# A change to a kernel

A Trainium2 kernel in raw Bass. Each change is traced through the code before it is run; then its result is given, and at the end why.

## The inputs

From the reference program:

~~~python
kernel_name = 'mk_macaron_d2_jaxref_r8_332c07'
~~~

The reference program's inputs, by name, type and shape:

~~~text
L0_attn_x: float32 [4, 1024, 128]
L0_attn_w_qkv: float32 [3072, 128]
L0_attn_w_out: float32 [128, 1024]
L0_attn_b_out: float32 [128]
L0_ffn_ln1_weight: float32 [128]
L0_ffn_ln1_bias: float32 [128]
L0_ffn_ln2_weight: float32 [128]
L0_ffn_ln2_bias: float32 [128]
L0_ffn_qkv_weight: float32 [192, 128]
L0_ffn_proj_weight: float32 [128, 128]
L0_ffn_router_weight: float32 [8, 128]
L0_ffn_moe_w1: float32 [8, 128, 256]
L0_ffn_moe_w2: float32 [8, 256, 128]
L1_attn_A: float32 [32, 32]
L1_attn_Bm: float32 [32, 128]
L1_attn_C: float32 [128, 32]
L1_attn_D: float32 [128, 128]
L1_attn_ln_w: float32 [128]
L1_attn_ln_b: float32 [128]
L1_attn_W1: float32 [512, 128]
L1_attn_b1: float32 [512]
L1_attn_W2: float32 [128, 512]
L1_attn_b2: float32 [128]
L1_ffn_w1: float32 [512, 128]
L1_ffn_b1: float32 [512]
L1_ffn_w2: float32 [128, 512]
L1_ffn_b2: float32 [128]
~~~

## The kernel

This version passes the check below. Parts that the changes do not touch are left out, as marked.

~~~python
import concourse.bass as bass
from concourse import mybir
from contextlib import ExitStack
F32 = mybir.dt.float32
F16 = mybir.dt.float16
U32 = mybir.dt.uint32
ALU = mybir.AluOpType
ACT = mybir.ActivationFunctionType
AX = mybir.AxisListType
NB, SEQ, D = 4, 1024, 128
GROUPS = SEQ // 128
EPS = 1e-5
# ... lines 13 to 21 left out
FC = 4
STATE = 32
def causal_moe_ffn(nc, S, tag, s_weights, weights_loaded, att, late_loads):
# ... lines 25 to 28 left out
    with ExitStack() as ctx:
# ... lines 30 to 50 left out
        after = sb("after", [128, NB, D])
# ... lines 52 to 73 left out
        def grp(t, g):
            return t[:, g, :, :]
# ... lines 76 to 84 left out
        sgn = att["big"][1][:, 8192:10240].bitcast(F32).rearrange("p (i c d) -> p i c d", i=2, c=FC)
        alpha = sb("alpha", [128, FC + 1])
# ... lines 87 to 94 left out
        with nc.Block() as block:
# ... lines 96 to 224 left out
            def _(pe):
# ... lines 226 to 290 left out
                def binarised():
                    pe.wait_ge(s_qkv, ONE + NB * GROUPS)
                    for i in range(2):
                        pe.wait_ge(s_bin, i + 1)
                        for c in range(FC):
# ... lines 296 to 333 left out
            def _(dve):
                def v_stats(g):
                    dve.wait_ge(S["x_loaded"][g], 16)
                    xg = grp(x, g)
# ... lines 338 to 343 left out
                def v_norm1(g, b):
                    dve.wait_ge(s_root, ONE + g + 1)
                    dve.wait_ge(s_turn1, ONE + g)
                    xg = grp(x, g)
# ... lines 348 to 446 left out
                def add_expert(g, b, e):
                    dve.wait_ge(s_down, ONE + EXPERTS * g + e + 1)
                    dve.wait_ge(s_add, ONE + EXPERTS * g + e)
                    xg = grp(x, g)
# ... lines 451 to 455 left out
                def residual(g):
                    xg = grp(x, g)
# ... lines 458 to 508 left out
                def binarise():
                    dve.wait_ge(*S["others_loaded"])
                    dve.tensor_reduce(alpha[:, 0:FC], b1, AX.X, ALU.add, apply_absolute_value=True)
                    dve.tensor_reduce(alpha[:, FC:FC + 1], b2, AX.XY, ALU.add, apply_absolute_value=True)
                    dve.drain()
                    dve.tensor_scalar(alpha[:, 0:FC], alpha[:, 0:FC], 1.0 / D, None, ALU.mult)
                    dve.tensor_scalar(alpha[:, FC:FC + 1], alpha[:, FC:FC + 1], 1.0 / (FC * 128), None, ALU.mult)
                    dve.drain()
                    dve.wait_ge(s_sign, 2)
                    for i, w in enumerate((b1, b2)):
                        for c in range(FC):
                            a = alpha[:, c:c + 1] if i == 0 else alpha[:, FC:FC + 1]
# ... lines 521 to 568 left out
def load_second_half(nc, ctx, A, S, load):
    load("bin1", [128, FC * D], A["bin1"])
    load("bin2", [128, FC * 128], A["bin2"])
# ... lines 572 to 575 left out
    load("mlp1", [128, FC * 128], A["mlp1"])
    load("mlp2", [128, FC * D], A["mlp2"])
    load("chunk_bias", [128, 2 * FC], A["chunk_bias"])
    load("rows", [128, 4, D], A["rows"].partition_broadcast(128))
def layouts_second_half(f):
    import numpy as np
    chunks_first = lambda w: w.reshape(FC, 128, -1).transpose(1, 0, 2).reshape(128, -1)
    return {
# ... lines 584 to 587 left out
        "chunk_bias": np.concatenate([f("L1_ffn_b1").reshape(FC, 128).T, f("L1_attn_b1").reshape(FC, 128).T], 1),
# ... lines 589 to 711 left out
def ffn_and_recurrence(nc, S, out, s_store, tag):
# ... lines 713 to 719 left out
    with ExitStack() as ctx:
# ... lines 721 to 732 left out
        after = sb("after", [128, NB, D])
# ... lines 734 to 752 left out
        h_pre = [sb(f"h_pre{c}", [128, 512]) for c in range(FC)]
        h_post = [sb(f"h_post{c}", [128, 512]) for c in range(FC)]
# ... lines 755 to 759 left out
        Z_AT = {1: (0,), 2: (1,), 3: (), 4: (), 5: (), 6: (2,), 7: (3, 4, 5, 6), 8: (7,)}
# ... lines 761 to 770 left out
        BIAS = {"a": 0, "r": FC, "z": 0}
# ... lines 772 to 788 left out
        def grp(g):
            return x[:, g, :, :]
        USE = {}
        EARLY = 4
        for g in range(-1, GROUPS + 1):
            e, r, a = ("e", g + 2), ("r", g - 1), ("a", g + 1)
            order = [("e", g + 1, range(EARLY if g + 1 in SOON else 0, CHUNKS))]
            if g == -1:
                order += [e + ((0, 1),), a + (range(FC),), e + ((2, 3),)]
            elif g == LATE:
                order += [(k, of, range(FC)) for k, of in (("z", 3), r, ("z", 4), ("z", 5), ("z", 6))]
            else:
                order += [r + (range(FC),), a + (range(FC),)]
                order += [("z", of, range(FC)) for of in Z_AT.get(g, ())]
                if g + 2 in SOON:
                    order += [e + (range(EARLY),)]
            for k, of, chunks in order:
                if 0 <= of < GROUPS:
                    for c in chunks:
# ... lines 808 to 830 left out
        with nc.Block() as block:
# ... lines 832 to 884 left out
            def _(pe):
# ... lines 886 to 904 left out
                def spend(ns):
                    if dense[0]:
                        return
                    spent[0] += ns
                    credit[0] += ns
                    if credit[0] >= quota[0] and scanned[0] < limit[0]:
                        step(quota[0] >= 360.0)
                        credit[0] = min(credit[0] - quota[0], quota[0])
                def hold(ns):
                    credit[0] -= ns
                def pause(n, stirred=False):
                    for _ in range(min(n, limit[0] - scanned[0])):
                        step(False)
                        if stirred:
                            stir(1, scan[1])
                limit, dense, spent = [0], [False], [0.0]
                def need(*key):
                    needed.setdefault(key, scanned[0])
                def turn_tiles(src, signal, bank, key):
                    for s in range(NB):
                        ins = nc.tensor.transpose(bank[:, s * 128:(s + 1) * 128], src[:, s, :], ident[:, :])
                        if s == NB - 1:
                            ins.then_inc(signal, 1)
                            issued[key] = scanned[0]
                        spend(150)
                def p_turn1(g):
                    pe.wait_ge(s_xn1, ONE + g + 1)
                    pe.wait_ge(s_qkv, ONE + NB * g)
                    turn_tiles(xn1, s_turn1, front, ("turn1", g))
                def p_qkv(g, s):
                    if s == 0:
                        need("turn1", g)
                        pe.wait_ge(s_ln1T, ONE + g + 1)
                    else:
                        need("qkv", g, s - 1)
                    pe.wait_ge(s_qkv, ONE + NB * g + s)
                    nc.tensor.matmul(front[:, 0:QKV], ln1T[:, s * 128:(s + 1) * 128], wqkv[:, :],
                                     start=True, stop=True).then_inc(s_q, 1)
                    issued["qkv", g, s] = scanned[0]
                    spend(680)
                def p_turn2(g, h):
                    pe.wait_ge(s_heads, ONE + g + 1)
                    pe.wait_ge(s_gshift, ONE + g)
                    if g == 0:
                        pe.wait_ge(s_qkv, ONE + 2 * NB)
                    if h >= 0:
                        pe.wait_ge(s_nT["r"], ONE + h + 1)
                    turn_tiles(pvs[:, 0:NB, :], s_turn2, turn, ("turn2", g))
                def p_proj(g):
                    need("turn2", g)
                    pe.wait_ge(s_headsT, ONE + g + 1)
                    for s in range(NB):
                        ins = nc.tensor.matmul(turn[:, s * 128:(s + 1) * 128], headsT[:, s * 128:(s + 1) * 128],
                                               wproj[:, :], start=True, stop=True)
                        if s == NB - 1:
                            ins.then_inc(s_proj, 1)
                        spend(245)
                def p_turn3(g):
                    pe.wait_ge(s_xn2, ONE + g + 1)
                    turn_tiles(xn2, s_turn3, turn, ("turn3", g))
                def p_router(g, s):
                    if s == 0:
                        need("turn3", g)
                        pe.wait_ge(s_x2T, ONE + g + 1)
                    ins = nc.tensor.matmul(turn[:, s * EXPERTS:(s + 1) * EXPERTS],
                                           x2T[g % 2][:, s * 128:(s + 1) * 128], wrouter[:, :],
                                           start=True, stop=True)
                    if s == NB - 1:
                        ins.then_inc(s_logit, 1)
                def up_product(k, g, c, weights, rhs):
                    u = USE[k, g, c]
                    if u >= 2:
                        need("h", u - 2, 0)
                        need("h", u - 2, 1)
                        pe.wait_ge(s_h, ONE + 2 * (u - 1))
                    for j in range(2):
                        half = slice(256 * j, 256 * (j + 1))
                        ins = nc.tensor.matmul(up[u % 2][:, half], weights, rhs[:, half],
                                               start=(j == 0), stop=True, skip_group_check=True)
                        if j == 1:
# ... lines 985 to 992 stand in the diff
                def e_down(g, e, routed=None):
                    u = USE["e", g, 2 * e + 1]
                    pe.wait_ge(s_add, ONE + EXPERTS * g + max(e - 1, 0))
                    if e == 1 and g >= 2:
                        pe.wait_ge(s_x["r"], ONE + g - 2)
                        pe.wait_ge(s_x["z"], ONE + z_before(g - 1))
                    for s in range(NB):
                        if s % 2 == 0:
                            need("h", u - 1, s // 2)
                            need("h", u, s // 2)
                            pe.wait_ge(s_h, ONE + 2 * u + s // 2 + 1)
                        for c in (2 * e, 2 * e + 1):
                            ins = nc.tensor.matmul(down[e % 2][:, s * 128:(s + 1) * 128],
                                                   hT[c % H_RING][:, s * 128:(s + 1) * 128],
                                                   w2[:, c * 128:(c + 1) * 128],
                                                   start=(c % 2 == 0), stop=(c % 2 == 1))
                            if s == NB - 1 and c == 2 * e + 1:
                                ins.then_inc(s_expert, 1)
                            spend(245)
                        if routed is not None:
                            p_router(routed, s)
                def p_turn(k, g):
                    pe.wait_ge(s_xn[k], ONE + g + 1)
                    turn_tiles(xn[k][g % 2], s_turn[k], turn_of(k, g), ("turn", k, g))
                def p_up(k, g, chunks=range(FC)):
                    pe.wait_ge(s_nT[k], ONE + g + 1)
                    for c in chunks:
                        up_product(k, g, c, W1[k][:, c * 128:(c + 1) * 128], nT[k][g % 2])
                def p_down(k, g, chunks):
                    for c in chunks:
                        u = USE[k, g, c]
                        if k == "r" and c == 0:
                            pe.wait_ge(s_add, ONE + EXPERTS * min(g + 3, GROUPS))
                            pe.wait_ge(s_x["z"], ONE + z_before(g + 1) - (g == GROUPS - 1))
                        if k == "z" and c == 0:
                            if odd(k, g):
                                pe.wait_ge(s_x["z"], ONE + FREE[g])
                            else:
                                pe.wait_ge(s_x["r"], ONE + r_before(g))
                        for s in range(NB):
                            if s % 2 == 0:
                                need("h", u, s // 2)
                                pe.wait_ge(s_h, ONE + 2 * u + s // 2 + 1)
                            ins = nc.tensor.matmul(misc(k, g)[:, s * 128:(s + 1) * 128],
                                                   hidden(k, g)[c][:, s * 128:(s + 1) * 128],
                                                   W2[k][:, c * 128:(c + 1) * 128], start=(c == 0 and s == 0),
                                                   stop=(c == FC - 1), skip_group_check=True)
                            if c == FC - 1 and s == NB - 1:
                                ins.then_inc(s_down[k], 1)
                            spend(245)
                def p_input(g):
                    pe.wait_ge(s_nT["p"], ONE + g + 1)
                    if g == 0:
                        pe.wait_ge(s_wide, ONE + 1)
                    nc.tensor.matmul(scan[g % 2][:, :], wideB[:, :], nT["p"][g % 2][:, :], start=True,
                                     stop=False, skip_group_check=True)
                    spend(900)
                def p_mix(g):
                    pe.wait_ge(s_tanh, ONE + 128 * (g + 1))
                    pe.wait_ge(s_gshift, ONE + min(g + 3, GROUPS))
                    for s in range(NB):
                        part = slice(128 * s, 128 * (s + 1))
                        nc.tensor.matmul(turn[:, part], state[g % 2][:, part], wideC[:, :],
                                         start=True, stop=False)
                        spend(200)
                        ins = nc.tensor.matmul(turn[:, part], nT["p"][g % 2][:, part], rnnD[:, :],
                                               start=False, stop=True)
                        if s == NB - 1:
                            ins.then_inc(s_out, 1)
                        spend(245)
                def experts(g, h):
                    back, ahead = g + 1 < GROUPS, g + 2 < GROUPS
                    dense[0] = True
                    if g not in SOON:
                        e_up(g, 0)
                    if ahead and g > 0:
                        p_turn1(g + 2)
                    if h >= 0:
                        p_mix(h)
                    if g not in SOON:
                        e_up(g, 1)
                    dense[0] = False
                    e_down(g, 0)
                    if g == 0:
                        p_turn1(g + 2)
                    for e in range(1, EXPERTS - 1):
                        e_up(g, e + 1)
                        if e <= 3 and ahead:
                            p_qkv(g + 2, e - 1)
                        if e == 5 and back:
                            p_turn3(g + 1)
                        e_down(g, e, g + 1 if e == 6 and back else None)
                        if e == 1 and h >= 0:
                            p_turn("r", h)
                        if e == 2 and back:
                            p_turn2(g + 1, h)
                        if e == 3 and ahead:
                            p_qkv(g + 2, 3)
                        if e == 3 and back:
                            p_proj(g + 1)
                    issued["exp", g + 2] = issued["gexp", g + 1] = scanned[0] - 2
                    needed["exp", g + 2] = needed["gexp", g + 1] = scanned[0]
                def second(G, h):
                    pre, post, later = G < GROUPS, h >= 0, Z_AT.get(G - 1, ())
                    if post:
                        if G + 1 < GROUPS:
                            hold(1400)
                        p_up("r", h, (0, 1))
                        hold(900)
                    if pre:
                        e_down(G, EXPERTS - 1)
                    if post:
                        p_up("r", h, (2, 3))
                        p_down("r", h, (0, 1, 2) if later else (0, 1))
                    else:
                        pause(10, G == 1)
                    if G == 0:
                        e_up(1, 0)
                        stir(10, scan[1])
                    if pre:
                        p_turn("a", G)
                    if G == 0:
                        stir(3, scan[1])
                    if post:
                        p_down("r", h, (3,) if later else (2,))
                    else:
                        pause(3, G == 1)
                    if pre:
                        p_up("a", G)
                        p_down("a", G, (0, 1))
                    else:
                        pause(10, G == 1)
                    for of in later:
                        if not pre:
                            stir(9, scan[0])
                            pe.wait_ge(s_sstats["z"], ONE + GROUPS)
                            stir(5, scan[0])
                        p_turn("z", of)
                        if not pre:
                            stir(3, scan[0])
                    if pre:
                        p_down("a", G, (2, 3))
                    else:
                        pause(3, G == 1)
                    for of in later:
# ... lines 1138 to 1146 stand in the diff
                        e_up(1, 1)
                        stir(10, scan[1])
                    if pre:
                        p_turn("p", G)
                    if G == 0:
                        stir(3, scan[1])
# ... lines 1153 to 1159 stand in the diff
                        p_input(G)
                def last_scanned(h, later):
                    dense[0] = True
                    p_turn("z", later[0])
# ... lines 1164 to 1171 stand in the diff
                    p_down("r", h, range(FC))
                    p_turn("z", later[2])
                    p_down("z", later[1], range(FC))
                    p_up("z", later[2])
                    p_turn("z", later[3])
                    p_down("z", later[2], range(FC))
                    p_up("z", later[3])
                    p_down("z", later[3], range(FC))
                def prologue():
                    p_turn2(0, -1)
                    stir(3, scan[1])
                    p_proj(0)
                    stir(10, scan[1])
                    pe.wait_ge(s_stats2, ONE + 1)
                    stir(6, scan[1])
                    p_turn3(0)
                    stir(3, scan[1])
                    for s in range(NB):
                        p_router(0, s)
                prologue()
                for g in range(-1, GROUPS + 1):
                    G, h = g + 1, g - 1
                    limit[0] = 128 * min(max(g + 1, 0), GROUPS)
                    credit[0] = 0.0
                    quota[0] = QUOTA[g]
                    if G < GROUPS:
                        experts(G, h)
                    elif h >= 0 and g != LATE:
                        p_mix(h)
                        stir(8, scan[0])
                        pe.wait_ge(s_sstats["r"], ONE + GROUPS)
                        stir(5, scan[0])
                        p_turn("r", h)
                        stir(3, scan[0])
                    if g == LATE:
                        last_scanned(h, Z_AT[LATE])
                    else:
                        second(G, h)
                    if DBG: print('BODY', g, 'spent', spent[0], 'left', limit[0] - scanned[0])
                    spent[0] = 0.0
                    pause(128)
            @block.scalar
            def _(act):
                done, limit = [0], [0]
                def tanhs(n):
                    while done[0] < n:
                        m = done[0]
                        g, t = divmod(m, 128)
                        b = g % 2
                        if t == 0 and g >= 2:
                            act.wait_ge(s_out, ONE + g - 1)
                        at = lambda tile: tile.rearrange("p (s t) -> p s t", t=128)[:, :, t]
                        act.wait_ge(s_step, ONE + m + 1)
                        nc.scalar.activation(at(state[b][0:STATE, :]), at(scan[b][0:STATE, :]),
                                             ACT.Tanh).then_inc(s_tanh, 1)
                        done[0] += 1
                def between(*key):
                    n = max(issued.get(key, 0) + 1, done[0] + 1)
                    tanhs(min(n, needed.get(key, n), limit[0]))
                    if DBG: print('ACT', key, 'issued', issued.get(key), 'needed', needed.get(key), 'slot', done[0])
                def halves(key, place):
                    for j in range(2):
                        if j == 0 or done[0] < needed.get(key, done[0]):
                            between(*key)
                        place(j, slice(256 * j, 256 * (j + 1)))
                def a_ln1T(g):
                    key = ("turn1", g)
                    between(*key)
                    act.wait_ge(s_turn1, ONE + g + 1)
                    act.wait_ge(s_q, ONE + NB * g)
                    nc.scalar.activation(ln1T[:, 0:256], front[:, 0:256], ACT.Identity, bias=lnb1[:, :],
                                         scale=lnw1[:, :])
                    between(*key)
                    nc.scalar.activation(ln1T[:, 256:512], front[:, 256:512], ACT.Identity, bias=lnb1[:, :],
                                         scale=lnw1[:, :]).then_inc(s_ln1T, 1)
                def a_qkv(g, s):
                    between("qkv", g, s)
                    if s == 0:
                        act.wait_ge(s_heads, ONE + max(g - 1, 0))
                    act.wait_ge(s_q, ONE + NB * g + s + 1)
# ... lines 1252 to 1288 left out
                def gelus(k, g):
                    for c in range(FC):
# ... lines 1291 to 1355 left out
            def _(dve):
# ... lines 1357 to 1409 left out
                def add_expert(g, e):
                    dve.wait_ge(s_expert, ONE + EXPERTS * g + e + 1)
                    dve.wait_ge(s_add, ONE + EXPERTS * g + e)
                    xg = grp(g)
# ... lines 1414 to 1418 left out
                def residual(g):
                    xg = grp(g)
                    dve.scalar_tensor_tensor(xg, after[:, :, :], 0.5, xg, ALU.mult, ALU.add)
                    dve.drain()
                def n_stats(k, g, src):
                    dve.drain()
                    for s in range(NB):
                        dve.bn_stats(sstats[k][:, s, :], src[:, s, :])
                    dve.drain()
                    for s in range(NB):
                        last = dve.bn_aggr(smv[k][:, s, :], sstats[k][:, s, :])
                    last.then_inc(s_sstats[k], 1)
                def n_norm(k, g, src):
                    dve.wait_ge(s_sroot[k], ONE + g + 1)
                    dve.wait_ge(s_turn[k], ONE + g)
                    for s in range(NB):
                        last = dve.tensor_scalar(xn[k][g % 2][:, s, :], src[:, s, :], smv[k][:, s, 0:1],
                                                 root[k][:, 1, s:s + 1], ALU.subtract, ALU.mult)
                    last.then_inc(s_xn[k], 1)
                def n_T(k, g):
                    dve.wait_ge(s_turn[k], ONE + g + 1)
                    if k in ("a", "r", "z") and g > 0:
                        dve.wait_ge(s_up, ONE + USE[k, g - 1, FC - 1] + 1)
                    if k == "r":
                        dve.tensor_scalar(nT[k][g % 2][:, :], turn_of(k, g)[:, :], S["lnw_rnn"], S["lnb_rnn"],
                                          ALU.mult, ALU.add).then_inc(s_nT[k], 1)
                    else:
                        dve.tensor_copy(nT[k][g % 2][:, :], turn_of(k, g)[:, :]).then_inc(s_nT[k], 1)
                def update_bin(k, g):
                    dve.wait_ge(s_down[k], ONE + g + 1)
                    dve.scalar_tensor_tensor(resid[:, :, :], misc(k, g)[:, :].rearrange("p (s d) -> p s d", d=D), 0.5,
                                             rows[:, 3, :].unsqueeze(1).broadcast_to([128, NB, D]), ALU.mult, ALU.add)
                    dve.drain()
                    dve.tensor_tensor(grp(g), grp(g), resid[:, :, :], ALU.add).then_inc(s_x[k], 1)
                def v_mix(g):
                    dve.wait_ge(s_out, ONE + g + 1)
                    dve.tensor_tensor(mixed[:, :, :], turn[:, :].rearrange("p (s d) -> p s d", d=D),
                                      xn["p"][g % 2][:, :, :], ALU.add)
                    n_stats("r", g, mixed)
                def v_resid(g):
                    y = xn["r"][0]
                    dve.drain()
                    dve.tensor_tensor(resid[:, :, :], y[:, :, :],
                                      rows[:, 0, :].unsqueeze(1).broadcast_to([128, NB, D]), ALU.mult)
                    dve.drain()
                    dve.tensor_tensor(resid[:, :, :], resid[:, :, :],
                                      rows[:, 1, :].unsqueeze(1).broadcast_to([128, NB, D]), ALU.add)
                    dve.drain()
                    dve.tensor_tensor(grp(g), grp(g), resid[:, :, :], ALU.add)
                    dve.drain()
                def update_mlp(g):
                    dve.wait_ge(s_down["r"], ONE + g + 1)
                    dve.tensor_tensor(grp(g), misc("r", g)[:, :].rearrange("p (s d) -> p s d", d=D), grp(g),
                                      ALU.add).then_inc(s_x["r"], 1)
                def experts(g, h):
                    back, ahead = g + 1 < GROUPS, g + 2 < GROUPS
                    for e in range(EXPERTS):
                        add_expert(g, e)
                        if e == 0 and back:
                            F.v_values(dve, g + 1)
                        if e == 0 and h >= 0:
                            n_norm("r", h, mixed)
                        if e == 1 and back:
                            F.v_heads(dve, g + 1)
                        if e == 1 and h >= 0:
                            n_T("r", h)
                        if e == 2 and h >= 0:
                            v_resid(h)
                        if e == 3 and back:
                            v_after(g + 1)
                        if e == 4 and back:
                            v_norm2(g + 1)
                        if e == 4 and ahead:
                            F.v_scores(dve, g + 2)
                            F.v_shift(dve, g + 2)
                        if e == 5 and back:
                            v_logits(g + 1)
                            residual(g + 1)
                def second(G, h):
                    pre, post, later = G < GROUPS, h >= 0, Z_AT.get(G - 1, ())
                    if pre:
                        n_stats("a", G, grp(G))
                        n_norm("a", G, grp(G))
                        n_T("a", G)
                    if later:
                        update_mlp(h)
                    for of in later:
                        n_stats("z", of, grp(of))
                    if G + 1 < GROUPS:
                        v_weights(G + 1)
                    for of in later:
                        n_norm("z", of, grp(of))
                        n_T("z", of)
                    if G + 3 < GROUPS:
                        F.v_stats(dve, G + 3)
                    if pre:
                        update_bin("a", G)
                        n_stats("p", G, grp(G))
                        n_norm("p", G, grp(G))
                        n_T("p", G)
                    if post and not later:
                        update_mlp(h)
                    if G + 3 < GROUPS:
                        F.v_norm1(dve, G + 3)
                    if G == LATE:
                        normed(Z_AT[LATE][0])
                    for of in later:
                        update_bin("z", of)
                def normed(of):
                    n_stats("z", of, grp(of))
                    n_norm("z", of, grp(of))
# ... lines 1530 to 1547 stand in the diff
                    dve.drain()
                    update_bin("z", later[3])
                for half in state:
                    last = dve.memset(half[:, :], 0.0)
                last.then_inc(s_zero, 1)
                F.v_scores(dve, 1)
                F.v_shift(dve, 1)
                v_after(0)
                F.v_stats(dve, 2)
                v_norm2(0)
                residual(0)
                v_logits(0)
                F.v_norm1(dve, 2)
                v_weights(0)
                for g in range(-1, GROUPS + 1):
                    G, h = g + 1, g - 1
                    if g == LATE:
                        last_scanned(h, Z_AT[g])
                        continue
                    if h >= 0:
                        v_mix(h)
                    if G < GROUPS:
                        experts(G, h)
                    elif h >= 0:
                        n_norm("r", h, mixed)
                        n_T("r", h)
                        v_resid(h)
                    second(G, h)
DBG = False
QUOTA = {-1: 0.0, 0: 395.0, 1: 428.0, 2: 428.0, 3: 385.0, 4: 385.0, 5: 365.0, 6: 385.0, 7: 430.0, 8: 0.0}
HEADS, HD, BLK, LEVELS = 16, 64, 16, 5
HH = HEADS // 2
FINE = SEQ // BLK
NBLK = [FINE // 2 ** (l + 1) for l in range(1, LEVELS + 1)]
BASE = [FINE + sum(NBLK[:l]) for l in range(LEVELS)]
QBLK = 96
assert BASE[-1] + NBLK[-1] == QBLK - 1
COLS = [SEQ // 2 ** l for l in range(LEVELS + 1)]
COL0 = [sum(COLS[:l]) for l in range(LEVELS + 1)]
X_UP, M_UP, A_UP, N_UP, Y_UP, DEN_UP = 16.0, 16.0, 256.0, 256.0, 64.0, 64.0
ATT_EPS = 1e-8
MASK0 = -3e38
LEAST = 1e-20
LOW = 32
def attention_layouts(f):
    import numpy as np
    w = f("L0_attn_w_qkv").reshape(3, HEADS, HD, D).transpose(0, 2, 1, 3).reshape(3, HD, HEADS * D)
    p = np.arange(128)
    head, i = p // BLK, p % BLK
    sel = np.zeros((128, 2, BLK, HEADS), np.float16)
    for half in range(2):
        sel[p, half, i, head + HH * half] = 1
    selT = sel.transpose(3, 1, 2, 0).reshape(HEADS, -1)
    own = np.zeros((128, 2, HEADS), np.float32)
    for half in range(2):
        own[p, half, head + HH * half] = 1
    return {
        "att_wq": w[0], "att_wk": w[1], "att_wv": w[2],
        "att_wo": f("L0_attn_w_out").T.reshape(HEADS, HD, D).transpose(1, 0, 2).reshape(HD, HEADS * D),
        "att_bias": f("L0_attn_b_out").reshape(1, D),
        "att_sel": sel.reshape(128, -1), "att_selT": np.concatenate([selT, np.zeros((LOW - HEADS, selT.shape[1]), np.float16), selT]),
        "att_own": own.reshape(128, -1),
        "att_mask": np.where(np.arange(BLK)[None, :] > i[:, None], MASK0, 0.0).astype(np.float32),
    }
def load_attention(nc, ctx, A, S, load):
    load("att_sel", [128, 2 * BLK * HEADS], A["att_sel"], F16)
    load("att_selT", [128, 2 * BLK * 128], A["att_selT"], F16, rows=LOW + HEADS)
    load("att_mask", [128, BLK], A["att_mask"])
    load("att_bias", [128, 1, D], A["att_bias"].partition_broadcast(128))
ATT_W = ("att_wq", "att_wk", "att_wv", "att_wo")
def attention_memory(nc, ctx, A, S, load):
    att = {n: ctx.enter_context(nc.sbuf_tensor("att_" + n, [128, HEADS * D], F16)) for n in ("Nhi", "Nlo")}
    att["Mhi"], att["Mlo"] = (S["att_M"][:, i * HEADS * D:(i + 1) * HEADS * D] for i in range(2))
    att["undo"] = ctx.enter_context(nc.sbuf_tensor("att_undo", [128, 4], F32))
    att["big"] = [S["att_big0"], ctx.enter_context(nc.sbuf_tensor("att_big1", [128, 2 * 32 * HEADS * BLK], F16))]
    att["values"] = ctx.enter_context(nc.sbuf_tensor("att_values", [128, QBLK // 2, 2, D], F16))
    for i, n in enumerate(ATT_W):
        att[n] = att["big"][0][0:HD, 4096 * i:4096 * (i + 1)].bitcast(F32)
        load(att[n], A[n])
    S_own = ctx.enter_context(nc.sbuf_tensor("att_own", [128, 2 * HEADS], F32))
# ... lines 1628 to 2308 left out
        S = {"x": sb("x_all", [128, GROUPS, NB, D])}
# ... lines 2310 to 2422 left out
~~~

## The check

Each version is built for the chip and then run in the instruction-level simulator with its race detector on. The run must end, and the outputs must be finite and agree with the reference within bounds. A version can fail by a data race, a semaphore race, a deadlock, NaN or inf, wrong values, a read of memory that it has not written, or a refusal by the build. The simulator fills memory that was never written with NaN and refuses most reads of bytes that still belong to an earlier tile.

## Change 1, to the kernel above

~~~diff
--- before.py
+++ after.py
@@ -985,8 +985,8 @@
                             ins.then_inc(s_up, 1)
                             issued["h", u, 0] = issued["h", u, 1] = scanned[0]
                         spend(470)
-                def e_up(g, e):
-                    for c in (2 * e, 2 * e + 1):
+                def e_up(g, e, chunks=(0, 1)):
+                    for c in (2 * e + i for i in chunks):
                         if c == 0:
                             pe.wait_ge(s_x2T, ONE + g + 1)
                         up_product("e", g, c, w1[:, c * 128:(c + 1) * 128], x2T[g % 2])
@@ -1138,9 +1138,11 @@
                         p_up("z", of)
                         p_down("z", of, (0, 1))
                     if post and not later:
-                        e_up(G + 1, 0)
+                        e_up(G + 1, 0, (0,))
+                        hold(900)
+                        e_up(G + 1, 0, (1,))
                         p_down("r", h, (3,))
-                        e_up(G + 1, 1)
+                        e_up(G + 1, 1, (0,))
                     if not post:
                         pause(14, G == 1)
                     if G == 0:
@@ -1153,7 +1155,7 @@
                     for of in later:
                         p_down("z", of, (2, 3))
                     if post and not later:
-                        pause(2)
+                        e_up(G + 1, 1, (1,))
                     if not post:
                         pause(3, G == 1)
                     if pre:
@@ -1164,8 +1166,9 @@
                     p_mix(h)
                     dense[0] = False
                     p_up("z", later[0])
+                    p_down("z", later[0], (0, 1))
                     p_turn("r", h)
-                    p_down("z", later[0], range(FC))
+                    p_down("z", later[0], (2, 3))
                     p_turn("z", later[1])
                     p_up("r", h)
                     p_up("z", later[1])
@@ -1530,18 +1533,20 @@
                 def last_scanned(h, later):
                     n_T("z", later[0])
                     v_mix(h)
-                    normed(later[1])
+                    n_stats("z", later[1], grp(later[1]))
                     n_norm("r", h, mixed)
+                    n_norm("z", later[1], grp(later[1]))
                     n_T("r", h)
+                    n_stats("z", later[2], grp(later[2]))
                     v_resid(h)
+                    n_T("z", later[1])
+                    n_norm("z", later[2], grp(later[2]))
                     update_bin("z", later[0])
-                    n_T("z", later[1])
-                    normed(later[2])
+                    n_T("z", later[2])
+                    n_stats("z", later[3], grp(later[3]))
                     update_mlp(h)
-                    n_stats("z", later[3], grp(later[3]))
-                    n_T("z", later[2])
+                    n_norm("z", later[3], grp(later[3]))
                     update_bin("z", later[1])
-                    n_norm("z", later[3], grp(later[3]))
                     n_T("z", later[3])
                     dve.drain()
                     update_bin("z", later[2])
~~~

### Trace

1. The hunks, in order.
- `e_up` gains `chunks`; the default keeps `c = 2e, 2e+1`. Touches `up[u % 2]`, `s_up`, `s_h`, `s_x2T`.
- PE `second`, case `post and not later`: `e_up(G+1, 0)` is split around `hold(900)`, and `e_up(G+1, 1)` issues only chunk 2.
- Same case: `pause(2)` becomes chunk 3, placed after `p_turn("p", G)` and before `p_input(G)`.
- PE `last_scanned`: `p_down("z", later[0])` is split around `p_turn("r", h)`. Touches `misc`, `turn_of`, `s_down["z"]`.
- DVE `last_scanned`: reordered. Touches `smv["z"]`, `root["z"]`, `xn["z"][g % 2]`, `nT["z"][g % 2]`, `resid`, `turn_of`, `s_x`.

2. Constants. `Z_AT[LATE]` needs four entries, so LATE = 7, h = 6, G = 8 and later = (3, 4, 5, 6). `post and not later` needs G ≥ 2 and `Z_AT[G-1]` empty, so G = 4, 5, 6, with expert group 5, 6, 7.

3. Does the PE order of up products still match `USE`? The order is a(G) chunks 0 to 3, then e chunks 0, 1, 2, 3, with no other `up_product` between them. `p_turn("p")` and `p_down` do not count in `s_up`. The `u` sequence is unchanged. The `c == 0` wait on `s_x2T` still fires on the first call.

4. Can chunk 3, now behind `p_turn("p", G)`, close a cycle? `p_turn("p", G)` waits for `s_xn["p"]`. On the DVE that comes from `update_bin("a", G)`, `n_stats("p")` and `n_norm("p")`. These need `s_down["a"]`, which PE issued earlier, and the GpSimd root of "p". If ACT's list holds the activation of chunk 3 before work that this chain needs, ACT waits on PE while PE waits on ACT. ACT's order is left out. The moved call sits where the DVE chain leaves PE idle, and nothing printed shows the cycle. `hold` and the removed `pause(2)` change only the `step` interleave. ACT follows that through `issued` and `needed`, and `pause(128)` finishes the scan.

5. PE split in `last_scanned`. The PE order is now:
 p_turn z3, p_mix 6, p_up z3, p_down z3 (0,1), p_turn r6, p_down z3 (2,3), p_turn z4, p_up r6, p_up z4, p_down r6, p_turn z5, p_down z4, p_up z5, p_turn z6, p_down z5, p_up z6, p_down z6.
 The accumulation of z3 is open while r6 transposes write. `second` already puts `p_turn("r")` results in `turn` under the `s_nT["r"]` wait of `p_turn2`, and the down products go to `misc`. The Trainium skill, PSUM page, states that `first_mm` clears bits only in the bank holding the output. The accumulation is therefore safe if `turn_of("r", 6)` is not `misc("z", 3)`. Both definitions are left out. `start=(c == 0 and s == 0)` still fires once.

6. Deadlock in the tail, PE against DVE.
 - p_down z3 at c == 0 waits for `s_x["z"]` FREE[3] or `s_x["r"]` r_before(3). It precedes s_down z3 and s_down r6 in both versions, so the value comes from earlier bodies.
 - p_turn r6 needs `n_norm r`, which follows `n_stats z4` and needs no later PE work.
 - `n_norm z4` waits for `s_turn["z"] ≥ ONE+4`, which is p_turn z3.
 - `n_T z4` needs p_turn z4 and the `s_up` of z3 chunk 3. Both are early.
 - `n_norm z5` waits for p_turn z4.
 - `update_bin z3` needs s_down z3, which is done.
 - `n_T z5` needs p_turn z5, which follows p_down r6. That waits for `s_x["z"] ≥ ONE + z_before(7)`. At most that is update_bin z3, now just before `n_T z5`, so it is met.
 - p_down z4 may wait for `s_x["r"]` of update_mlp 6, now after `n_T z5`. `n_T z5` needs only p_turn z5, which precedes p_down z4, so there is no cycle.
 - `n_norm z6` waits for p_turn z5. `update_bin z4` needs p_down z4, which does not need z6.
 - `n_T z6` needs p_turn z6 and the ups of z5.
 The order of roots and gelus is left out. The root of z5 is now needed before `update_bin z3`, and the root of z6 before `update_bin z4`. A cycle would arise if root z6 were taken after work that depends on `s_x["z"]` of z4. p_up z5 follows p_down z4 and is not shown to need that value.

7. Statistics buffers. `n_stats z5` overwrites `smv["z"]` after `n_norm z4` has read it. `n_stats` opens with `dve.drain()`, and `n_norm z4` waited on `s_sroot` for GpSimd's read, so that pair is ordered. `n_stats z6` follows `n_norm z5` in the same way. GpSimd's write of `root["z"]` for z5 follows s_sstats of z5, which comes after the drain that covers `n_norm z4`. `mixed` and `smv["r"]` are separate under k = "r".

8. `xn` and `nT`. `n_norm z5` writes `xn["z"]`, last read by p_turn z4, and waits for `s_turn ≥ ONE+5`. `n_T z5` writes `nT["z"]`, last read by the ups of z4, and waits for the ups of z4. Both are closed by printed waits.

9. `resid`. `v_resid` ends in a drain before `update_bin z3`. Between `update_bin z3` (last read of `resid`) and `update_bin z4` stands the drain in `n_stats z6`. Between update z4 and update z5 stands the kept `dve.drain()`. `n_stats z6` reads `grp(6)`, written by `v_resid(6)` and by `update_mlp(6)`.

10. Order on `grp(6)`. In the old code `update_mlp(h)` came first and `n_stats("z", later[3], grp(later[3]))` second, with h = 6 and later[3] = 6. `update_mlp(6)` is `tensor_tensor(grp(g), misc("r", g)..., grp(g), ALU.add)`, which adds the MLP output into `grp(6)`. In `second`, the line `if later: update_mlp(h)` likewise stands before `n_stats("z", of, ...)`. The new order is `n_stats z6`, `update_mlp(6)`, `n_norm z6`. The mean and variance are taken from `grp(6)` before the MLP update, then applied to `grp(6)` after it. The LayerNorm of group 6 uses the wrong statistics on every schedule.

11. Is the same pair also unordered? `n_stats` reads `grp(6)` in `bn_stats` and then drains, so the write by `update_mlp` is ordered after that read. Next, `update_mlp` writes `grp(6)` with `.then_inc(s_x["r"], 1)`, and `n_norm z6` reads `src[:, s, :]` of `grp(6)` directly afterwards. Its waits are `s_sroot["z"] ≥ ONE+7` and `s_turn["z"] ≥ ONE+6`.
 - The first follows the stats of z6, which precede the update.
 - The second is p_turn z5, issued before p_down z4, so it does not follow `s_x["r"]` of group 6.
 No drain and no wait on `s_x["r"]` stands between them. The old code had the opening drain of `n_stats`. The Trainium skill, VectorE page, warns that a same-engine read after write is not made safe by the pipeline flush. This is an unordered read after write in SBUF.

12. Weighing. Two faults are certain from the printed lines, and both lie on `grp(6)`. One is the unordered DVE read after write between `update_mlp(6)` and `n_norm("z", 6)`. The other is the stale statistics, which give finite wrong values. The race is met during the run, before outputs are compared, so it ranks first. A deadlock through the unprinted order would come earlier but is only possible. The forecast is a data race, with wrong values next.

Verdict before the run: it fails with a data race (chance of passing: 5 in 100).

### Result

The version failed with a data race.

~~~text
RaceCondition: Single-core race (core 0)
READ(x_all) without proper synchronization with prior op WRITE(x_all) which is DVE instruction #2876, but this READ is only synchronized with DVE instructions through #2875.
Prior Instruction I-24186 : DVE TensorTensor wait:S[r_down_r]>=8 out=[dt.float32@x_all_set+3072:[[4096, 128], [1, 512]]] in=[dt.float32@r_down1_set:[[512, 128], [1, 512]], dt.float32@x_all_set+3072:[[4096, 128], [1, 512]]] op=AluOpType.add  update:S[r_x_r]++1
Current Instruction I-24189 : DVE TensorScalarPtr wait:S[r_turned_z]>=7 out=[dt.float32@r_xn_z_set:[[512, 128], [1, 128]]] in=[dt.float32@x_all_set+3072:[[4096, 128], [1, 128]], dt.float32@r_mv_z_set:[[8, 128], [1, 1]], dt.float32@r_root_z_set+4:[[8, 128], [1, 1]]] op0=AluOpType.subtract reverse0=False op1=AluOpType.mult reverse1=False apply_transpose=False is_tensor_scalar_addr=False is_scalar_tensor_tensor=False is_tensor_tensor_scan=False negate_second_output=False 
~~~

## Trying a fix

Step 11 names this fault: I-24186 is `update_mlp(6)`, the write of `x_all` at 3072 = 6 × 512, and I-24189 is a read by `n_norm("z", 6)`, whose `r_turned_z>=7` is `ONE + 6`. Restoring stats after update also cures step 10's stale statistics.

~~~diff
--- before.py
+++ after.py
@@ -1544,6 +1544,6 @@
                     update_bin("z", later[0])
                     n_T("z", later[2])
+                    update_mlp(h)
                     n_stats("z", later[3], grp(later[3]))
-                    update_mlp(h)
                     n_norm("z", later[3], grp(later[3]))
                     update_bin("z", later[1])
~~~

The opening drain of `n_stats` again separates `update_mlp(6)` from both reads of `grp(6)`. No new cycle appears: `n_T z5` already waits for `p_turn z5`, issued behind `p_down r6`. The remaining risk is that `n_norm z6` now precedes `update_bin z4`, so `p_turn z6` could overwrite `misc("z", 4)` if `turn_of("z", 6)` shares its bank. The earlier `p_turn z5` raised no such race against z3, so passing is likely. Chance of passing: 85 in 100.

The patched version passed the check.

The run confirms that this order clears the race, and the bank risk named in the forecast raised no fault in it; that risk was a guess at the left-out `turn_of` and `misc`. The patched version was not run on a chip. The patch cures the fault and gives up one reordered pair: the statistics of group 6 wait for `update_mlp` again. No hunk was tested alone.

## Why change 1 failed

The Trainium skill, "VectorE: DVE Perf Modes", says the per-op flush does not make a same-engine read after write safe. Before the change, the `dve.drain()` that opens `n_stats` stood between `update_mlp(6)` and `n_norm("z", 6)`. The change moved that call ahead of `update_mlp(6)`, and no drain or wait took its place.

A chip would be harmed (not run): the code takes mean and variance before the update. Whether this read itself would be stale is less certain, since for a tensor input the page measured staleness at the tail of the tile just written, and I-24189 reads the first 128 of the 512 columns.

The trace in hindsight. Step 11 decided it, with the pair and both waits right. Step 10's stale statistics are real in the code; the patched version removes them, and no run shows their size.

Step 5 is false in "`second` already puts `p_turn("r")`": the call stands in PE `experts`, the main loop and `last_scanned`. Step 6 is false in "`n_T z5` needs only p_turn z5": it also waits on `s_up` for z4 chunk 3, issued earlier, so no cycle follows.

Steps 4 to 6 rested on left-out lines (ACT's and GpSimd's order, `turn_of`, `misc`, `z_before`, `r_before`, `FREE`). The patched version keeps the PE edits and the other DVE moves and passes, which settles the doubts of steps 4 to 6 for the simulator.

To carry over. When DVE helper calls are reordered in raw Bass, list for each writer the drain or wait that stood before the next reader, including one at the head of a moved helper such as `n_stats`, and check that one still stands there in the new order. Check also whether two group indices, here `h` and `later[3]`, name the same bytes.
